# A change to a kernel

A Trainium2 kernel in raw Bass. Each change is traced through the code before it is run; then its result is given, and at the end why.

## The inputs

The reference program's inputs, by name, type and shape:

~~~text
x: float32 [16, 512, 256]
ctx_768: float32 [16, 1601, 192]
L0_xattn_Wq: float32 [256, 256]
L0_xattn_Wk: float32 [192, 256]
L0_xattn_Wv: float32 [192, 256]
L0_xattn_Wo: float32 [256, 256]
L0_xattn_bo: float32 [256]
L0_ffn_w_gate: float32 [704, 256]
L0_ffn_w_up: float32 [704, 256]
L0_ffn_w_down: float32 [256, 704]
~~~

## The kernel

This version passes the check below. Parts that the changes do not touch are left out, as marked.

~~~python
from contextlib import ExitStack
# ... lines 2 to 8 stand in the diff
AX_X = mybir.AxisListType.X
P = 128
HEADS, HEAD_DIM = 16, 16
PER_GROUP = 4
PHASES = HEADS // PER_GROUP
D = HEADS * HEAD_DIM
NQ = 512
QT = NQ // P
# ... lines 17 to 25 stand in the diff
EXPONENT_BITS = 0x7F800000
PIECES = 4
POST_AT = [
    [3, 8, 10, 11, 15, 16, 18, 21, 24, 25, 26, 29, 29, 34],
    [24, 28, 30, 34, 36, 36, 38, 38, 41, 42, 45, 50, 52, 53],
# ... lines 31 to 48 left out
    half = 2 * key_tiles
    at = {}
# ... lines 51 to 97 left out
        for h, event in zip(PRE_AT, pre, strict=True):
# ... lines 99 to 106 left out
        self.heads_T = heads_T
        self.stats, self.mean_var, self.rstd = stats, mean_var, rstd
        self.xq, self.xq_grid, self.xq_small, self.xq_T = xq, xq_grid, xq_small, xq_T
        self.h, self.h_grid, self.h_small, self.h_T = h, h_grid, h_small, h_T
def build(nc, x, ctx_768, Wq, Wk, Wv, Wo, bo, w_gate, w_up, w_down, out):
    B = x.shape[0]
    NK, C = ctx_768.shape[1:]
    F = w_gate.shape[0]
    KEY_TILES = -(-NK // P)
    TAIL = NK - (KEY_TILES - 1) * P
    C1 = C - P
    FT = -(-F // P)
    FTAIL = F - (FT - 1) * P
    STEPS = PHASES * KEY_TILES
    KW = NK + NK % 2
    V1 = HEAD_DIM + 1
    assert B % 2 == 0 and B >= 4 and D == 2 * P and KEY_TILES == 13 and FT == 6
    def key_rows(m):
        return P if m < KEY_TILES - 1 else TAIL
    def chunk(c):
# ... lines 127 to 133 stand in the diff
    gate_w = [min(GW, F - j * GW) for j in range(-(-F // GW))]
    EVENTS = {kind: events(kind, KEY_TILES, len(gate_w)) for kind in ("first", "middle", "last", "tail")}
    PROLOGUE = [("load_ctx", 0), ("load_k",), ("load_x",), ("load_ctx", 1), ("load_q",), ("load_v",), ("load_o",),
                ("ctx_T", 0, 0), ("ctx_T", 0, 1), ("load_ctx", 2), ("ln1_stats",),
                ("ctx_T", 1, 0), ("ctx_T", 1, 1), ("load_ctx", 3), ("ln1_apply",),
                ("k_proj", 0, 0), ("ctx_T", 2, 0), ("ctx_T", 2, 1), ("k_proj", 0, 1), ("x_T", 0), ("x_T", 1),
                ("k_proj", 0, 2), ("ctx_T", 3, 0), ("ctx_T", 3, 1), ("q_proj", 0), ("k_proj", 0, 3)]
    assert CHUNKS == 4
    PROLOGUE += ([("stack", 0, j) for j in range(PER_GROUP)] + [("stack", 1, 0)] + [("bias",), ("q_proj", 1)]
                 + [("k_proj", 1, c) for c in range(CHUNKS)] + [("v_proj", n) for n in range(7)])
    EARLY = len(PROLOGUE) - 10
    def split_number(kind, event):
        name, half = event[:2]
        e = [("q_proj", half)] + [("k_proj", half, c) for c in range(CHUNKS)]
        if kind == "start":
            e = [e for e in PROLOGUE if e[0] in ("q_proj", "k_proj") and e[1] == half]
        return (CHUNKS + 1) * half + e.index(event)
# ... lines 151 to 156 left out
    R_START, R_FIRST, R_BODY = (len(ROUND[k]) for k in ("start", "first", "middle"))
    PIECE_RING, SCORE_RING = 3, 2
# ... lines 159 to 164 left out
        return event[0] in ("x_T", "ctx_T", "xq_T", "h_T", "w_T", "heads_out", "heads_T", "maxima", "bias")
# ... lines 166 to 178 left out
    def sequence(kind):
# ... lines 180 to 217 left out
        for g in range(PHASES):
# ... lines 219 to 234 left out
            for m, fill in enumerate(steps):
                upto = round(NPIECE * sum(window[:m + 1]) / sum(window)) if sum(window) else 0
                items = [(SCORE_PLACE[j], ("scores", g * KEY_TILES + m, j)) for j in range(PER_GROUP)]
                items += [((i + PIECE_SHIFT) / (upto - n), ("piece", (g + 1) % PHASES, n + i)) for i in range(upto - n)]
                total, done = sum(c for c, _ in fill) or 1, 0
                for c, item in fill:
                    items.append(((done + c / 2) / total, item))
                    done += c
                seq += [item for _, item in sorted(items, key=lambda t: t[0])]
# ... lines 244 to 251 stand in the diff
    def later(batch, n):
        return batch[0], batch[1] + n
    def at_start(batch):
        return batch[0] is None and batch[1] == 0
    def index(batch):
        return count(batch, 1, 0)
# ... lines 258 to 266 left out
        batch, k = round_number(kind, batch, event)
# ... lines 268 to 275 left out
    ctx = ExitStack()
    with ctx:
        def sb(name, shape, dt):
            return ctx.enter_context(nc.sbuf_tensor(name, shape, dt))
        def ps(name, shape, dt):
# ... lines 281 to 297 stand in the diff
        wq_sb = sb("wq_sb", [P, 2, D], F32)
        wo_sb = sb("wo_sb", [P, 2, D], F32)
        wk_sb = sb("wk_sb", [P, 2, D], F32)
        wv_sb = sb("wv_sb", [P, 2, D], F32)
        x_in = sb("x_in", [P, QT, D], F32)
# ... lines 303 to 316 stand in the diff
        stats2 = sb("stats2", [P, 6], F32)
# ... lines 318 to 324 stand in the diff
        h = sb("h", [P, 2, F], F32)
# ... lines 326 to 335 stand in the diff
        zero = sb("zero", [P, 1], F32)
        piece_ps = ps("piece_ps", [P, PIECE_RING, 512], F32)
        score_ps = ps("score_ps", [P, SCORE_RING, 512], F32)
        out_ps = ps("out_ps", [P, 512], F32)
        work_ps = ps("work", [P, 2, 512], F32)
        work_filled = sem("work_filled")
        work_drained = [sem(f"work_drained{i}") for i in range(2)]
        scores_ready = sem("scores_ready")
        probs_ready = sem("probs_ready")
        pv_done = sem("pv_done")
        group_taken = sem("group_taken")
# ... lines 347 to 353 stand in the diff
        resid_ready = sem("resid_ready")
        ln2_step = sem("ln2_step")
        ln2_rstd = sem("ln2_rstd")
        xq_step = sem("xq_step")
        xq_round = sem("xq_round")
        tanh_ready = sem("tanh_ready")
        silu_step = sem("silu_step")
        inv_ready = sem("inv_ready")
        h_step = sem("h_step")
        h_round = sem("h_round")
# ... lines 364 to 369 stand in the diff
        o_loaded = sem("o_loaded")
        ident_ready = sem("ident_ready")
        x_loaded = sem("x_loaded")
        resid_loaded = sem("resid_loaded")
        ctx_loaded = [sem(f"ctx_loaded{i}") for i in range(2)]
        w_loaded = [sem(f"w_loaded{i}") for i in range(2)]
# ... lines 376 to 382 stand in the diff
            n = 1
            for size in shape:
                n *= size
            ap = ap[:, first:first + n]
            return ap if len(shape) == 1 else ap.rearrange("p (a b) -> p a b", a=shape[0])
        def quarter(kind, t):
# ... lines 389 to 405 stand in the diff
            return work_drained[work_bank(kind, batch, event)], bank_rounds(kind, batch, event) + 1
        def run(eng, body):
            body("first", (None, 0))
            with eng.Fori(0, (B - 2) // 2) as i:
                body("middle", (i, 1))
                body("middle", (i, 2))
            body("last", (None, B - 1))
            body("tail", (None, B))
# ... lines 414 to 422 left out
        out_rows = out.rearrange("b (p t) d -> b p t d", t=QT)
        def resid_batch(kind, batch):
            return later(batch, -1)
# ... lines 426 to 430 left out
        def _(sp):
            def load_192(to, w):
                sp.dma_start(to[:, 0, :], w[0:P, :]).then_inc(kv_loaded, 16)
                sp.dma_start(to[P - C1:P, 1, :], w[P:C, :]).then_inc(kv_loaded, 16)
# ... lines 435 to 445 left out
            def handle(kind, batch, event):
# ... lines 447 to 454 left out
                elif name == "load_o":
                    sp.dma_start(wo_sb[:], Wo.rearrange("(k p) n -> p k n", p=P)).then_inc(o_loaded, 16)
                    sp.dma_start(bias_row, bo.rearrange("(a d) -> a d", a=1)).then_inc(o_loaded, 16)
                elif name == "load_x":
                    body_before_done(kind, batch, ("x_T", 1))
                    sp.dma_start(x_in[:], x_rows[index(nxt)]).then_inc(x_loaded, 16)
                elif name == "load_ctx":
                    c = event[1]
                    a, w = chunk(c)
                    if c >= 2:
                        sp.wait_ge(work_filled, rounds_until(kind, batch, ("ctx_T", c - 2, 1)))
# ... lines 466 to 472 left out
                    else:
                        sp.dma_start(ctx_in[0:w, c % 2, 0, :], ctx_768[index(nxt), a:a + w, :]
                                     ).then_inc(ctx_loaded[c % 2], 16)
                elif name == "load_resid":
                    if kind != "first":
                        sp.wait_ge(*drained(kind, batch, ("out_proj", QT - 1)))
                    sp.dma_start(resid[:], x_rows[index(batch)]).then_inc(resid_loaded, 16)
                elif name == "stack":
                    g, j = event[1:]
                    par = g % 2
# ... lines 483 to 511 stand in the diff
                if kind == "first":
                    sp.wait_ge(work_filled, rounds_until("start", None, start_event))
                elif kind != "start":
                    sp.wait_ge(scores_ready, count(batch, NSCORES * PHASES, 0))
# ... lines 516 to 518 left out
            load_w(1)
            def body(kind, batch):
                for _, es in sorted(EVENTS[kind].items()):
                    for e in es:
# ... lines 523 to 529 stand in the diff
                name = event[0]
                if name == "q_proj":
                    return [("x_T", 0), ("x_T", 1)]
                if name == "k_proj":
                    return [("ctx_T", event[2], 0), ("ctx_T", event[2], 1)]
                if name == "out_proj":
                    return [("heads_T", event[1])]
                if name == "heads_T":
                    return [("heads_out", PHASES - 1)]
# ... lines 539 to 543 left out
            def open_round(kind, batch, event):
                rounds = [round_number(kind, batch, e) for e in operands(event)]
                last = {(n * R_BODY + k) % 2: ((reg, n), k + 1) for (reg, n), k in rounds}
                (reg, n), k = round_number(kind, batch, event)
                last[(n * R_BODY + k) % 2] = (reg, n), k - 1
                for bank, ((reg, n), k) in sorted(last.items()):
# ... lines 550 to 552 left out
            def fill(kind, batch, event, part):
                nxt = (None, 0) if kind == "start" else later(batch, 1)
                old = later(batch, -1)
                name = event[0]
                work = work_ps[:, work_bank(kind, batch, event), :]
                if part == 0:
# ... lines 559 to 566 stand in the diff
                    for t in range(QT):
                        last = pe.transpose(work[:, t * P:(t + 1) * P], x_in[:, t, k * P:(k + 1) * P], ident[:])
                elif name == "ctx_T":
                    c, of = event[1:]
                    if kind == "start" and (c, of) == (0, 0):
                        pe.wait_ge(ident_ready, 2)
                    pe.wait_ge(ctx_loaded[c % 2], count(nxt, 32, 16 * (c // 2 + 1)))
                    a, w = chunk(c)
                    lo = 0 if of == 0 else C - P
                    for t in range(-(-w // P)):
                        r = min(P, w - t * P)
                        last = pe.transpose(work[:, t * P:t * P + r], ctx_in[0:r, c % 2, t, lo:lo + P], ident[0:r, 0:r])
                elif name == "q_proj":
# ... lines 580 to 582 left out
                    last = pe.matmul(work[:], wq_sb[:, part, e * P:(e + 1) * P], x_T[:, part, :],
                                     start=(part == 0), stop=(part == 1))
                elif name == "k_proj":
# ... lines 586 to 589 left out
                    if part == 0:
                        last = pe.matmul(work[:, 0:w], wk_sb[:, 0, e * P:(e + 1) * P], ctx_T[:, 0, a:a + w], start=True, stop=False)
                    else:
                        last = pe.matmul(work[:, 0:w], wk_sb[P - C1:P, 1, e * P:(e + 1) * P], ctx_T[P - C1:P, 1, a:a + w], start=False, stop=True)
                elif name == "v_proj":
                    m, u = 2 * event[1] + part, part
                    if kind == "start" and m == 0:
                        pe.wait_ge(kv_loaded, 4 * 16)
                    r, a = key_rows(m), m * P
                    pe.matmul(work[0:r, u * D:(u + 1) * D], ctx_T[:, 0, a:a + r], wv_sb[:, 0, :], start=True, stop=False)
# ... lines 600 to 607 stand in the diff
                    for t in range(QT):
                        last = pe.transpose(work[:, t * P:(t + 1) * P], group_out[:, t * P:(t + 1) * P], ident[:])
                elif name == "heads_T":
                    for k in range(2):
                        last = pe.transpose(work[:, k * P:(k + 1) * P], heads[:, old[1] % 2, event[1], k * P:(k + 1) * P], ident[:])
                elif name == "out_proj":
                    for k in range(2):
                        last = pe.matmul(work[:, 0:D], quarter(kind, event[1]).heads_T[:, k, :], wo_sb[:, k, :], start=(k == 0), stop=(k == 1))
                elif name == "xq_T":
                    pe.wait_ge(xq_round, count(old, 3 * QT, 3 * (event[1] + 1)))
                    for k in range(2):
                        last = pe.transpose(work[:, k * P:(k + 1) * P], quarter(kind, event[1]).xq[:, k * P:(k + 1) * P], ident[:])
                elif name == "gate_up":
# ... lines 621 to 623 left out
                    for k in range(2):
                        last = pe.matmul(work[:, u * GW:u * GW + w], quarter(kind, t).xq_T[:, k, :], wgu_T[:, k, u, j * GW:j * GW + w],
                                         start=(k == 0), stop=(k == 1))
                elif name == "h_T":
                    t, of = event[1:]
                    pe.wait_ge(h_round, count(old, 3 * QT, 3 * (t + 1)))
# ... lines 630 to 632 left out
                elif name == "down":
                    for c in range(2 * part, 2 * part + 2):
                        n = P if c < FT - 1 else FTAIL
                        last = pe.matmul(work[:, 0:D], quarter(kind, event[1]).h_T[0:n, c, :], wd_T[0:n, c, :], start=(c == 0), stop=(c == FT - 1))
                elif name == "w_T":
                    i, of = event[1:]
                    pe.wait_ge(w_round, 3 * (i + 1))
                    if i < 6:
                        rows = P if i < FT - 1 else FTAIL
                        for u in range(4):
                            last = pe.transpose(work[:, u * P:u * P + rows], h[0:rows, i % 2, u * P:(u + 1) * P], ident[0:rows, 0:rows])
                    else:
                        for c in range(4 * of, min(4 * of + 4, FT)):
                            n = P if c < FT - 1 else FTAIL
                            last = pe.transpose(work[0:n, (c % 4) * P:(c % 4 + 1) * P], h[:, i % 2, c * P:c * P + n], ident[:])
                if part == len(round_parts(event)) - 1:
                    last.then_inc(work_filled, 1)
            def scores(batch, g, m, j):
# ... lines 651 to 662 stand in the diff
                if m == 0:
                    if g or not at_start(batch):
                        pe.wait_ge(group_taken, count(batch, PHASES, g))
                for j in range(PER_GROUP):
                    last = pe.matmul(out_ps[32 * j:32 * j + V1, :], v_ones[0:r, batch[1] % 2, m, PER_GROUP * g + j, :],
                                     probs[0:r, step % 2, j, :], start=(m == 0), stop=(m == KEY_TILES - 1))
                last.then_inc(pv_done, 1)
            def piece(batch, g, n):
                par = g % 2
                j, t, c = n // (QT * PIECES), n // PIECES % QT, n % PIECES
                if t == 0 and c == 0:
                    pe.wait_ge(k_stacked[par][j], count(batch, 2 * KSTACKED, KSTACKED * (g // 2 + 1)))
# ... lines 675 to 683 stand in the diff
                        fill(kind, batch, *item)
                    elif what == "scores":
                        scores(*at_step(batch, item[0]), item[1])
                    elif what == "weighted":
# ... lines 688 to 693 left out
        def _(act):
            def handle(kind, batch, event):
                nxt = (None, 0) if kind == "start" else later(batch, 1)
                old = later(batch, -1)
# ... lines 698 to 701 left out
                this_drained = work_drained[work_bank(kind, batch, event)]
                act.wait_ge(work_filled, rounds_until(kind, batch, event))
                if name == "bias":
                    act.copy(bias[:], work[:, 0:D]).then_inc(this_drained, 1)
                elif name == "x_T":
                    act.copy(x_T[:, event[1], :], work[:]).then_inc(this_drained, 1)
                elif name == "ctx_T":
                    c, part = event[1:]
                    a, w = chunk(c)
# ... lines 711 to 732 stand in the diff
                    act.copy(quarter(kind, event[1]).xq_T, work[:, 0:D].rearrange("p (k t) -> p k t", k=2)).then_inc(this_drained, 1)
                elif name == "gate_up":
                    t, j = event[1:]
                    w, n = gate_w[j], len(gate_w)
                    if n * t + j >= 2:
                        act.wait_ge(silu_step, count(old, n * QT, n * t + j))
                    act.activation(tanh_g[:, (n * t + j) % 2, 0:w], work[:, 0:w], ACT.Tanh, scale=0.5).then_inc(tanh_ready, 1)
                elif name in ("h_T", "w_T"):
                    i, part = event[1:]
                    if name == "w_T" and i < 6:
                        rows = P if i < FT - 1 else FTAIL
                        act.copy(wgu_T[:, :, :, i * P:i * P + rows].rearrange("p k u r -> p u k r"),
                                 work[:].rearrange("p (u k r) -> p u k r", u=2, k=2)[:, :, :, 0:rows]).then_inc(this_drained, 1)
                        return
                    to = quarter(kind, i).h_T if name == "h_T" else wd_T[:, :, (i - 6) * P:(i - 5) * P]
                    if part == 0:
                        act.copy(to[:, 0:4, :], work[:].rearrange("p (c t) -> p c t", c=4)).then_inc(this_drained, 1)
                    else:
                        act.copy(to[:, 4, :], work[:, 0:P])
                        act.copy(to[0:FTAIL, 5, :], work[0:FTAIL, P:2 * P]).then_inc(this_drained, 1)
            def exp(batch, g, m, j):
                r, step = key_rows(m), g * KEY_TILES + m
                act.wait_ge(scores_ready, count(batch, NSCORES * PHASES, PER_GROUP * step + j + 1))
                if j == 0 and (not at_start(batch) or step >= 2):
                    act.wait_ge(pv_done, count(batch, STEPS, step - 1))
# ... lines 758 to 779 left out
        def _(dve):
# ... lines 781 to 793 left out
            def fp4_grid(src, grid, done, base):
                dve.wait_ge(done, base(5))
                dve.tensor_scalar(grid.bitcast(I32), src.bitcast(I32), EXPONENT_BITS, None, ALU.bitwise_and).then_inc(done, 1)
                dve.wait_ge(done, base(6))
                dve.tensor_scalar(grid, grid, 1.0, ROUNDER, ALU.max, ALU.mult).then_inc(done, 1)
            def handle(kind, batch, event):
# ... lines 800 to 802 left out
                if name in ROUNDS:
                    work = work_ps[:, work_bank(kind, batch, event), :]
                    this_drained = work_drained[work_bank(kind, batch, event)]
# ... lines 806 to 808 left out
                if name == "ln1_stats":
                    dve.wait_ge(x_loaded, count(nxt, 16, 16))
                    for t in range(QT):
                        last = dve.bn_stats(stats[:, t, :], x_in[:, t, :])
                    last.then_inc(ln1_step, 1)
                    dve.wait_ge(ln1_step, count(nxt, 3, 1))
                    dve.memset(pause[:], 0.0)
                    for t in range(QT):
                        last = dve.bn_aggr(mean_var[:, t, :], stats[:, t, :])
                    last.then_inc(ln1_step, 1)
                elif name == "ln1_apply":
                    dve.wait_ge(ln1_rstd, count(nxt, 2, 2))
                    for t in range(QT):
# ... lines 822 to 852 stand in the diff
                    filled()
                    v = work[:].rearrange("p (t j c) -> p t j c", t=QT, j=PER_GROUP)
                    dve.reciprocal(inv_sum[:], v[:, :, :, HEAD_DIM]).then_inc(inv_ready, 1)
                    dve.wait_ge(inv_ready, count(of, PHASES, g + 1))
                    w = PER_GROUP * HEAD_DIM
                    to = heads[:, of[1] % 2, :, g * w:(g + 1) * w].rearrange("p t (j c) -> p t j c", j=PER_GROUP)
                    dve.tensor_tensor(to, v[:, :, :, 0:HEAD_DIM],
                                      inv_sum[:].rearrange("p t (j o) -> p t j o", o=1).broadcast_to([P, QT, PER_GROUP, HEAD_DIM]),
                                      ALU.mult).then_inc(this_drained, 1)
                elif name == "out_proj":
# ... lines 863 to 868 stand in the diff
                    dve.wait_ge(ln2_step, count(old, 3 * QT, 3 * t + 1))
                    dve.memset(pause[:], 0.0)
                    dve.bn_aggr(q.mean_var, q.stats).then_inc(ln2_step, 1)
                elif name == "ln2_apply":
                    t = event[1]
                    dve.wait_ge(ln2_rstd, count(old, 2 * QT, 2 * (t + 1)))
                    dve.tensor_scalar(q.xq, x1[:, t, :], q.mean_var[:, 0:1], q.rstd, ALU.subtract, ALU.mult).then_inc(ln2_step, 1)
                    dve.wait_ge(ln2_step, count(old, 3 * QT, 3 * t + 3))
                    fp4_max(q.xq, q.xq_small, xq_step, lambda k: count(old, 7 * QT, 7 * t + k))
                elif name == "xq_scale":
                    base = (lambda k: count(old, 7 * QT, 7 * event[1] + k))
                    fp4_scale(q.xq, q.xq_small, xq_step, base)
                    fp4_grid(q.xq, q.xq_grid, xq_step, base)
                elif name == "gate_up":
                    t, j = event[1:]
                    w, n = gate_w[j], len(gate_w)
                    dve.wait_ge(tanh_ready, count(old, n * QT, n * t + j + 1))
                    half = (n * t + j) % 2
                    dve.scalar_tensor_tensor(out=tanh_g[:, half, 0:w], in0=tanh_g[:, half, 0:w], scalar=1.0, in1=work[:, 0:w],
                                             op0=ALU.add, op1=ALU.mult).then_inc(silu_step, 1)
                    dve.wait_ge(silu_step, count(old, n * QT, n * t + j + 1))
                    dve.scalar_tensor_tensor(out=q.h[:, j * GW:j * GW + w], in0=tanh_g[:, half, 0:w], scalar=0.5,
                                             in1=work[:, GW:GW + w], op0=ALU.mult, op1=ALU.mult).then_inc(this_drained, 1)
# ... lines 892 to 902 left out
                elif name in ("w_max", "w_scale", "w_grid"):
                    i = event[1]
                    base = (lambda k: 7 * i + k)
                    src = w_view(i)
                    small = h_small[0:src.shape[0], :, 0:src.shape[1] // BLOCK]
                    if name == "w_max":
# ... lines 909 to 912 left out
                        fp4_max(src, small, w_step, base)
                    elif name == "w_scale":
                        fp4_scale(src, small, w_step, base)
                    else:
                        fp4_grid(src, h_grid[0:src.shape[0], 0:src.shape[1]], w_step, base)
# ... lines 918 to 937 stand in the diff
                    if what == "piece":
                        reduce_piece(next_groups_batch(kind, batch, item[0]), *item)
# ... lines 940 to 947 stand in the diff
                    elif what == "round" and item[1] == len(round_parts(item[0])) - 1:
                        drain = item[0]
                if drain:
                    handle(kind, batch, drain)
# ... lines 952 to 954 left out
        def _(pool):
            pool.memset(ident[:], 0.0).then_inc(ident_ready, 1)
            pool.wait_ge(ident_ready, 1)
            pool.affine_select(out=ident[:], in_=ident[:], compare_op=ALU.not_equal, fill=1.0, base=0,
                               pattern=[[-1, P]], channel_multiplier=1).then_inc(ident_ready, 1)
# ... lines 960 to 971 stand in the diff
                pool.wait_ge(done, base(1))
                pool.tensor_tensor(src, src, grid, ALU.subtract).then_inc(done, 1)
                pool.wait_ge(done, base(2))
                n = src.shape[1] // BLOCK
                pool.tensor_tensor(fp4_blocks(src), fp4_blocks(src), over_block(scale, n), ALU.mult).then_inc(done, 1)
            def handle(kind, batch, event):
                nxt = (None, 0) if kind == "start" else later(batch, 1)
                old = later(batch, -1)
                name = event[0]
                if name in ("out_proj", "xq_scale", "h_grid"):
                    q = quarter(kind, event[1])
                if name == "ln1_stats":
                    pool.wait_ge(ln1_step, count(nxt, 3, 2))
                    pool.tensor_tensor(rstd[:], mean_var[:, :, 1], eps[:], ALU.add).then_inc(ln1_rstd, 1)
                    pool.wait_ge(ln1_rstd, count(nxt, 2, 1))
                    pool.tensor_tensor(rstd[:], rstd[:], minus_half[:], ALU.pow).then_inc(ln1_rstd, 1)
                elif name in ("q_proj", "k_proj"):
                    half = event[1]
                    if name == "q_proj":
                        n, a, w, parts = split_number(kind, event), 0, NQ, q_parts
# ... lines 992 to 1001 stand in the diff
                                       ALU.add).then_inc(resid_ready, 1)
                elif name == "out_proj":
                    t = event[1]
                    pool.wait_ge(ln2_step, count(old, 3 * QT, 3 * t + 2))
                    pool.tensor_tensor(q.rstd, q.mean_var[:, 1:2], eps[:, 0:1], ALU.add).then_inc(ln2_rstd, 1)
                    pool.wait_ge(ln2_rstd, count(old, 2 * QT, 2 * t + 1))
                    pool.tensor_tensor(q.rstd, q.rstd, minus_half[:, 0:1], ALU.pow).then_inc(ln2_rstd, 1)
                elif name == "xq_scale":
                    t = event[1]
                    fp4_round(q.xq, q.xq_grid, q.xq_small[:, 1, :], xq_step, count(old, 7 * QT, 7 * (t + 1)),
# ... lines 1012 to 1046 left out
~~~

## The check

Each version is built for the chip and then run in the instruction-level simulator with its race detector on. The run must end, and the outputs must be finite and agree with the reference within bounds. A version can fail by a data race, a semaphore race, a deadlock, NaN or inf, wrong values, a read of memory that it has not written, or a refusal by the build. The simulator fills memory that was never written with NaN and refuses most reads of bytes that still belong to an earlier tile.

## Change 1, to the kernel above

~~~diff
--- before.py
+++ after.py
@@ -2,7 +2,7 @@
 import concourse.bass as bass
 from concourse import mybir
 F32 = mybir.dt.float32
-BF16 = mybir.dt.bfloat16
+F32R = mybir.dt.float32r
 I32 = mybir.dt.int32
 ALU = mybir.AluOpType
 ACT = mybir.ActivationFunctionType
@@ -17,9 +17,11 @@
 BLOCK = 16
 LN_EPS = 1e-5
 SCORE_SCALE = HEAD_DIM ** -0.5
-STACK = [(0, 0), (0, 1), (0, 2), (1, 0), (1, 1), (2, 0)]
+STACK = [(0, 0), (0, 1), (1, 0)]
 SROWS = len(STACK) * HEAD_DIM
-SHIFT = 3
+SHIFT = 2
+HALF = P // 2
+PAIRS = PER_GROUP + 1
 TINY = 1e-12
 BELOW_TIE = 1.0 - 2.0 ** -22
 ROUNDER = 1.5 * 2.0 ** 22
@@ -127,7 +129,8 @@
         a = c * NQ
         return a, min(NQ, NK - a)
     CHUNKS = -(-NK // NQ)
-    piece_at = [NK * c // PIECES for c in range(PIECES + 1)]
+    PIECE_W = NK // PIECES // 2 * 2
+    piece_at = [(PIECE_W * c, PIECE_W * (c + 1)) for c in range(PIECES - 1)] + [(NK - (NK - PIECE_W * (PIECES - 1) + 1) // 2 * 2, NK)]
     NSCORES = PER_GROUP * KEY_TILES
     NPIECE = PER_GROUP * QT * PIECES
     GW = 256
@@ -244,8 +247,10 @@
                 n = upto
         return seq
     SEQUENCE = {k: sequence(k) for k in ("start", "first", "middle", "last", "tail")}
-    def slot(g, j):
-        return PER_GROUP if j == 0 and g >= 2 else j
+    def place(g, j):
+        half = j % 2 if g % 2 == 0 else 1 - j % 2
+        pair = PAIRS - 1 if j == 0 and g >= 2 else g % 2 * 2 + j // 2
+        return half, pair
     def count(batch, per, k):
         reg, n = batch
         return n * per + k if reg is None else reg * (2 * per) + (n * per + k)
@@ -281,17 +286,16 @@
             return ctx.enter_context(nc.psum_tensor(name, shape, dt))
         def sem(name):
             return ctx.enter_context(nc.semaphore(name))
-        k_stack = sb("k_stack", [SROWS + SHIFT, 2, PER_GROUP + 1, KW], BF16)
-        q_stack = sb("q_stack", [SROWS + SHIFT, 2, PER_GROUP + 1, NQ], BF16)
-        k_parts = sb("k_parts", [P, 2, 3, KW], BF16)
-        q_parts = sb("q_parts", [P, 2, 3, NQ], BF16)
+        k_stack = sb("k_stack", [P, PAIRS, KW], F32R)
+        q_stack = sb("q_stack", [P, PAIRS, NQ], F32R)
+        k_parts = sb("k_parts", [P, 2, 2, KW], F32)
+        q_parts = sb("q_parts", [P, 2, 2, NQ], F32)
         v_ones = sb("v_ones", [P, 2, KEY_TILES, HEADS, V1], F32)
         probs = sb("probs", [P, 2, PER_GROUP, NQ], F32)
         piece_max = sb("piece_max", [P, PER_GROUP * QT, PIECES], F32)
         neg_max = sb("neg_max", [P, PER_GROUP * QT], F32)
-        neg_rest = sb("neg_rest", [P, PER_GROUP * QT], F32)
-        neg_parts = sb("neg_parts", [P, P // (PER_GROUP * QT), PER_GROUP * QT], BF16)
-        neg_rows = sb("neg_rows", [SHIFT * PER_GROUP * QT, P], BF16)
+        neg_parts = sb("neg_parts", [P, P // (SHIFT * QT), SHIFT, QT], F32)
+        neg_rows = sb("neg_rows", [SHIFT * PER_GROUP * QT, P], F32)
         group_out = sb("group_out", [P, NQ], F32)
         inv_sum = sb("inv_sum", [P, QT, PER_GROUP], F32)
         heads = sb("heads", [P, 2, QT, D], F32)
@@ -303,14 +307,12 @@
         x_T = sb("x_T", [P, 2, NQ], F32)
         ctx_in = sb("ctx_in", [P, 2, 4, C], F32)
         ctx_T = sb("ctx_T", [P, 2, KW], F32)
-        rest = sb("rest", [P, 2, NQ], F32)
         stats = sb("stats", [P, QT, 6], F32)
         mean_var = sb("mean_var", [P, QT, 2], F32)
         rstd = sb("rstd", [P, QT], F32)
         wgu_T = sb("wgu_T", [P, 2, 2, F], F32)
         wd_T = sb("wd_T", [P, FT, D], F32)
         bias = sb("bias", [P, D], F32)
-        ones_row = sb("ones_row", [1, P], F32)
         resid = sb("resid", [P, QT, D], F32)
         heads_T = sb("heads_T", [P, 2, P], F32)
         x1 = sb("x1", [P, QT, D], F32)
@@ -318,7 +320,6 @@
         mean_var2 = sb("mean_var2", [P, 2], F32)
         rstd2 = sb("rstd2", [P, 1], F32)
         xq = sb("xq", [P, D], F32)
-        xq_grid = sb("xq_grid", [P, D], F32)
         xq_small = sb("xq_small", [P, 3, D // BLOCK], F32)
         xq_T = sb("xq_T", [P, 2, P], F32)
         tanh_g = sb("tanh_g", [P, 2, GW], F32)
@@ -326,10 +327,9 @@
         h_grid = sb("h_grid", [P, F], F32)
         h_small = sb("h_small", [P, 3, F // BLOCK], F32)
         h_T = sb("h_T", [P, FT, P], F32)
-        y = sb("y", [P, 2, D], F32)
         bias_row = resid[0:1, 0, :]
+        ones_row = heads_T[0:1, 0, :]
         ident = sb("ident", [P, P], F32)
-        ident16 = sb("ident16", [P, P], BF16)
         minus_half = sb("minus_half", [P, QT], F32)
         eps = sb("eps", [P, QT], F32)
         pause = sb("pause", [P, 1], F32)
@@ -347,7 +347,6 @@
         pieces_ready = sem("pieces_ready")
         pieces_max = sem("pieces_max")
         shift_step = sem("shift_step")
-        part0_ready = sem("part0_ready")
         split_step = sem("split_step")
         ln1_step = sem("ln1_step")
         ln1_rstd = sem("ln1_rstd")
@@ -364,6 +363,7 @@
         w_step = sem("w_step")
         w_round = sem("w_round")
         const_ready = sem("const_ready")
+        ones_ready = sem("ones_ready")
         cleared = sem("cleared")
         kv_loaded = sem("kv_loaded")
         q_loaded = sem("q_loaded")
@@ -376,7 +376,7 @@
         k_stacked = [[sem(f"k_stacked{i}_{j}") for j in range(PER_GROUP)] for i in range(2)]
         q_stacked = [[sem(f"q_stacked{i}_{j}") for j in range(PER_GROUP)] for i in range(2)]
         shift_loaded = [sem(f"shift_loaded{i}") for i in range(2)]
-        y_free = [sem(f"y_free{i}") for i in range(2)]
+        x1_free = [sem(f"x1_free{i}") for i in range(2)]
         KSTACKED = 16 * len(STACK)
         block = ctx.enter_context(nc.Block())
         def flat(ap, first, *shape):
@@ -389,17 +389,17 @@
             if kind != "tail":
                 return Quarter(
                     heads_T=heads_T[:], stats=stats2[:], mean_var=mean_var2[:], rstd=rstd2[:],
-                    xq=xq[:], xq_grid=xq_grid[:], xq_small=xq_small[:], xq_T=xq_T[:],
+                    xq=xq[:], xq_grid=h_grid[:, 0:D], xq_small=xq_small[:], xq_T=xq_T[:],
                     h=h[:, t % 2, :], h_grid=h_grid[:], h_small=h_small[:], h_T=h_T[:])
             old_probs = probs[:].rearrange("p s j q -> p (s j q)")
             old_v = v_ones[:, B % 2].rearrange("p m h v -> p (m h v)")
-            old_rest = rest[:].rearrange("p s q -> p (s q)")
+            old_parts = k_parts[:, 0, 0, :]
             small, big = 3 * D // BLOCK, 3 * F // BLOCK
             return Quarter(
                 heads_T=ctx_T[:, :, (QT + t) * P:(QT + t + 1) * P], xq_T=ctx_T[:, :, t * P:(t + 1) * P],
                 stats=stats[:, t, :], mean_var=mean_var[:, t, :], rstd=rstd[:, t:t + 1],
                 xq=x_in[:, t, :], xq_grid=x_T[:, t // 2, t % 2 * D:(t % 2 + 1) * D],
-                xq_small=flat(old_rest, t * small, 3, D // BLOCK), h_small=flat(old_rest, QT * small + t * big, 3, F // BLOCK),
+                xq_small=flat(old_parts, t * small, 3, D // BLOCK), h_small=flat(old_parts, QT * small + t * big, 3, F // BLOCK),
                 h=flat(old_v, t * F, F), h_grid=flat(old_probs, t * F, F),
                 h_T=h_T[:] if t % 2 else flat(old_probs, QT * F, FT, P))
         def drained(kind, batch, event):
@@ -483,29 +483,32 @@
                     now = -1 if kind == "start" else (g - (2 if j == 0 else 1)) % PHASES
                     of = batch if g > now >= 0 else nxt
                     half, first = g // 2, g % 2 * PER_GROUP
+                    row_half, pair = place(g, j)
+                    if kind == "start" and j == 0:
+                        sp.wait_ge(ones_ready, 2 * (g + 1))
                     if j == 0 and g % 2 == 0:
                         parts_split(of, half)
                     if j == 1 and kind != "start" and (kind != "first" or g != 1):
                         sp.wait_ge(scores_ready, count(batch, NSCORES * PHASES, NSCORES * now))
                     rows = slice((first + j) * HEAD_DIM, (first + j + 1) * HEAD_DIM)
                     for n, (qp, kp) in enumerate(STACK):
-                        to = slice(n * HEAD_DIM, (n + 1) * HEAD_DIM)
-                        sp.dma_start(q_stack[to, par, slot(g, j), :], q_parts[rows, half, qp, :]).then_inc(q_stacked[par][j], 16)
-                        sp.dma_start(k_stack[to, par, slot(g, j), 0:NK], k_parts[rows, half, kp, 0:NK]).then_inc(k_stacked[par][j], 16)
+                        to = slice(row_half * HALF + n * HEAD_DIM, row_half * HALF + (n + 1) * HEAD_DIM)
+                        sp.dma_start(q_stack[to, pair, :].bitcast(F32), q_parts[rows, half, qp, :]).then_inc(q_stacked[par][j], 16)
+                        sp.dma_start(k_stack[to, pair, 0:NK].bitcast(F32), k_parts[rows, half, kp, 0:NK]).then_inc(k_stacked[par][j], 16)
                 elif name == "maxima":
                     g = event[1]
                     sp.wait_ge(*drained(kind, batch, event))
-                    for n in range(SHIFT):
-                        r = PER_GROUP * QT
-                        first = slot(g, 0) // PER_GROUP
-                        sp.dma_start(q_stack[SROWS + n:SROWS + n + 1, g % 2, first:first + PER_GROUP, :].rearrange("o j (t c) -> o (j t) c", c=P),
-                                     neg_rows[n * r:(n + 1) * r, :]).then_inc(shift_loaded[g % 2], 16)
+                    for j in range(PER_GROUP):
+                        row_half, pair = place(g, j)
+                        to = slice(row_half * HALF + SROWS, row_half * HALF + SROWS + SHIFT)
+                        sp.dma_start(q_stack[to, pair, :].bitcast(F32).rearrange("n (t c) -> n t c", c=P),
+                                     neg_rows[j * SHIFT * QT:(j + 1) * SHIFT * QT, :]).then_inc(shift_loaded[g % 2], 16)
                 elif name == "w_T" and event[1] + 2 < 8 and (event[1] < 6 or event[2] == 1):
                     load_w(event[1] + 2)
                 elif name == "down":
                     t = event[1]
                     sp.wait_ge(*drained(kind, batch, event))
-                    sp.dma_start(out_rows[index(resid_batch(kind, batch)), :, t, :], y[:, t % 2, :]).then_inc(y_free[t % 2], 16)
+                    sp.dma_start(out_rows[index(resid_batch(kind, batch)), :, t, :], x1[:, t, :]).then_inc(x1_free[t % 2], 16)
             def parts_split(of, half):
                 sp.wait_ge(split_step, count(of, 4 * (CHUNKS + 1), 2 * (CHUNKS + 1) * (half + 1)))
             def body_before_done(kind, batch, start_event):
@@ -523,7 +526,7 @@
                         handle(kind, batch, e)
             run(sp, body)
             for n in range(2):
-                sp.wait_ge(y_free[n], 16 * (B * QT // 2 + 1))
+                sp.wait_ge(x1_free[n], 16 * (B * QT // 2 + 2))
         @block.tensor
         def _(pe):
             def operands(event):
@@ -559,8 +562,8 @@
                     open_round(kind, batch, event)
                 if name == "bias":
                     pe.wait_ge(o_loaded, 2 * 16)
-                    pe.wait_ge(const_ready, 7)
-                    last = pe.matmul(work[:, 0:D], ones_row[:], bias_row, start=True, stop=True)
+                    pe.wait_ge(const_ready, 5)
+                    last = pe.matmul(work[:, 0:D], ones_row, bias_row, start=True, stop=True)
                 elif name == "x_T":
                     k = event[1]
                     pe.wait_ge(ln1_step, count(nxt, 3, 3))
@@ -600,8 +603,8 @@
                     last = pe.matmul(work[0:r, u * D:(u + 1) * D], ctx_T[P - C1:P, 1, a:a + r], wv_sb[P - C1:P, 1, :], start=False, stop=True)
                 elif name == "maxima":
                     g = event[1]
-                    pe.wait_ge(shift_step, count(nxt if g == 0 else batch, 5 * PHASES, 5 * (g + 1)))
-                    last = pe.transpose(work[:, 0:P // 2].bitcast(BF16), neg_parts[:].rearrange("p s r -> p (s r)"), ident16[:])
+                    pe.wait_ge(shift_step, count(nxt if g == 0 else batch, 3 * PHASES, 3 * (g + 1)))
+                    last = pe.transpose(work[:, 0:P], neg_parts[:].rearrange("p j n t -> p (j n t)"), ident[:])
                 elif name == "heads_out":
                     g = event[1]
                     pe.wait_ge(group_taken, count(old if g == PHASES - 1 else batch, PHASES, g + 1))
@@ -651,12 +654,14 @@
                 par, r, n = g % 2, key_rows(m), PER_GROUP * m + j
                 if n == 0:
                     if g == 0 and at_start(batch):
-                        pe.wait_ge(cleared, 2 + PER_GROUP + 1)
-                    pe.wait_ge(shift_loaded[par], count(batch, 96, 48 * (g // 2 + 1)))
+                        pe.wait_ge(cleared, 2)
+                    pe.wait_ge(shift_loaded[par], count(batch, 128, 64 * (g // 2 + 1)))
                 if not at_start(batch) or g or n >= SCORE_RING:
                     pe.wait_ge(probs_ready, count(batch, NSCORES * PHASES, NSCORES * g + banks_free(n, SCORE_RING, NSCORES)))
-                pe.matmul(score_ps[0:r, n % SCORE_RING, :], k_stack[:, par, slot(g, j), m * P:m * P + r],
-                          q_stack[:, par, slot(g, j), :], start=True, stop=True).then_inc(scores_ready, 1)
+                half, pair = place(g, j)
+                rows = slice(half * HALF, half * HALF + SROWS + SHIFT)
+                pe.matmul(score_ps[0:r, n % SCORE_RING, :], k_stack[rows, pair, m * P:m * P + r],
+                          q_stack[rows, pair, :], start=True, stop=True).then_inc(scores_ready, 1)
             def weighted(batch, g, m):
                 r, step = key_rows(m), g * KEY_TILES + m
                 pe.wait_ge(probs_ready, count(batch, NSCORES * PHASES, PER_GROUP * (step + 1)))
@@ -675,9 +680,11 @@
                     pe.wait_ge(q_stacked[par][j], count(batch, 2 * KSTACKED, KSTACKED * (g // 2 + 1)))
                 if not at_start(batch) or g or n >= PIECE_RING:
                     pe.wait_ge(pieces_max, count(batch, PHASES * NPIECE, g * NPIECE + banks_free(n, PIECE_RING, NPIECE)))
-                lo, hi = piece_at[c], piece_at[c + 1]
-                pe.matmul(piece_ps[:, n % PIECE_RING, 0:hi - lo], q_stack[0:SROWS, par, slot(g, j), t * P:(t + 1) * P],
-                          k_stack[0:SROWS, par, slot(g, j), lo:hi], start=True, stop=True).then_inc(pieces_ready, 1)
+                lo, hi = piece_at[c]
+                half, pair = place(g, j)
+                rows = slice(half * HALF, half * HALF + SROWS)
+                pe.matmul(piece_ps[:, n % PIECE_RING, 0:hi - lo], q_stack[rows, pair, t * P:(t + 1) * P],
+                          k_stack[rows, pair, lo:hi], start=True, stop=True).then_inc(pieces_ready, 1)
             def body(kind, batch):
                 for what, *item in SEQUENCE[kind]:
                     if what == "round":
@@ -711,22 +718,22 @@
                     lo = 0 if part == 0 else P - C1
                     act.copy(ctx_T[lo:P, part, a:a + w], work[lo:P, 0:w]).then_inc(this_drained, 1)
                 elif name == "q_proj":
-                    act.copy(q_parts[:, event[1], 0, :], work[:]).then_inc(part0_ready, 1)
+                    act.copy(q_parts[:, event[1], 1, :], work[:]).then_inc(this_drained, 1)
                 elif name == "k_proj":
                     e, c = event[1:]
                     a, w = chunk(c)
-                    act.copy(k_parts[:, e, 0, a:a + w], work[:, 0:w]).then_inc(part0_ready, 1)
+                    act.copy(k_parts[:, e, 1, a:a + w], work[:, 0:w]).then_inc(this_drained, 1)
                 elif name == "v_proj":
                     m = 2 * event[1]
                     n = min(2, KEY_TILES - m)
                     r = key_rows(m)
                     if kind == "start" and m == 0:
-                        act.wait_ge(const_ready, 7)
+                        act.wait_ge(const_ready, 5)
                     act.copy(v_ones[0:r, nxt[1] % 2, m:m + n, :, 0:HEAD_DIM],
                              work[0:r, 0:n * D].rearrange("p (m h d) -> p m h d", m=n, h=HEADS)).then_inc(this_drained, 1)
                 elif name == "maxima":
                     n = SHIFT * PER_GROUP * QT
-                    act.copy(neg_rows[:], work[0:n, 0:P // 2].bitcast(BF16)).then_inc(this_drained, 1)
+                    act.copy(neg_rows[:], work[0:n, 0:P]).then_inc(this_drained, 1)
                 elif name == "heads_T":
                     act.copy(quarter(kind, event[1]).heads_T, work[:, 0:D].rearrange("p (k t) -> p k t", k=2)).then_inc(this_drained, 1)
                 elif name == "xq_T":
@@ -822,31 +829,19 @@
                         last = dve.tensor_scalar(x_in[:, t, :], x_in[:, t, :], mean_var[:, t, 0:1], rstd[:, t:t + 1],
                                                  ALU.subtract, ALU.mult)
                     last.then_inc(ln1_step, 1)
-                elif name in ("q_proj", "k_proj"):
-                    half = event[1]
-                    if name == "q_proj":
-                        n, a, w, parts = split_number(kind, event), 0, NQ, q_parts
-                    else:
-                        n, (a, w), parts = split_number(kind, event), chunk(event[2]), k_parts
-                    dve.wait_ge(part0_ready, count(nxt, 2 * (CHUNKS + 1), n + 1))
-                    if not (kind == "start" and n < 2):
-                        dve.wait_ge(split_step, count(nxt, 4 * (CHUNKS + 1), 2 * n - 2))
-                    dve.tensor_tensor(rest[:, n % 2, 0:w], work[:, 0:w], parts[:, half, 0, a:a + w],
-                                      ALU.subtract).then_inc(this_drained, 1)
+                    if kind == "start":
+                        write_ones()
                 elif name == "max_parts":
                     g = event[1]
                     of = nxt if g == 0 else batch
-                    step = (lambda k: count(of, 5 * PHASES, 5 * g + k))
+                    step = (lambda k: count(of, 3 * PHASES, 3 * g + k))
                     dve.wait_ge(pieces_max, count(of, PHASES * NPIECE, NPIECE * (g + 1)))
                     dve.tensor_reduce(neg_max[:], piece_max[:], AX_X, ALU.max, negate=True).then_inc(shift_step, 1)
                     dve.wait_ge(shift_step, step(1))
-                    dve.tensor_copy(neg_parts[:, 0, :], neg_max[:]).then_inc(shift_step, 1)
+                    by_head = neg_max[:].rearrange("p (j t) -> p j t", j=PER_GROUP)
+                    dve.tensor_copy(neg_parts[:, 0:PER_GROUP, 0, :].bitcast(F32R), by_head).then_inc(shift_step, 1)
                     dve.wait_ge(shift_step, step(2))
-                    dve.tensor_tensor(neg_rest[:], neg_max[:], neg_parts[:, 0, :], ALU.subtract).then_inc(shift_step, 1)
-                    dve.wait_ge(shift_step, step(3))
-                    dve.tensor_copy(neg_parts[:, 1, :], neg_rest[:]).then_inc(shift_step, 1)
-                    dve.wait_ge(shift_step, step(4))
-                    dve.tensor_tensor(neg_parts[:, 2, :], neg_rest[:], neg_parts[:, 1, :], ALU.subtract).then_inc(shift_step, 1)
+                    dve.tensor_tensor(neg_parts[:, 0:PER_GROUP, 1, :].bitcast(F32R), by_head, neg_parts[:, 0:PER_GROUP, 0, :], ALU.subtract).then_inc(shift_step, 1)
                 elif name == "heads_out":
                     g = event[1]
                     of = old if g == PHASES - 1 else batch
@@ -863,6 +858,7 @@
                     t = event[1]
                     filled()
                     dve.wait_ge(resid_ready, count(old, 1, 1))
+                    dve.wait_ge(x1_free[t % 2], count(old, 32, 16 * (t // 2 + 1)))
                     dve.tensor_tensor(x1[:, t, :], work[:, 0:D], resid[:, t, :], ALU.add).then_inc(this_drained, 1)
                     dve.wait_ge(*drained(kind, batch, event))
                     dve.bn_stats(q.stats, x1[:, t, :]).then_inc(ln2_step, 1)
@@ -918,20 +914,22 @@
                 elif name == "down":
                     t = event[1]
                     filled()
-                    dve.wait_ge(y_free[t % 2], count(old, 32, 16 * (t // 2 + 1)))
-                    dve.tensor_tensor(y[:, t % 2, :], work[:, 0:D], x1[:, t, :], ALU.add).then_inc(this_drained, 1)
+                    dve.tensor_tensor(x1[:, t, :], work[:, 0:D], x1[:, t, :], ALU.add).then_inc(this_drained, 1)
             def reduce_piece(batch, g, n):
                 j, t, c = n // (QT * PIECES), n // PIECES % QT, n % PIECES
-                row = (slot(g, j) - slot(g, 0) // PER_GROUP) * QT + t
+                row = j * QT + t
                 dve.wait_ge(pieces_ready, count(batch, PHASES * NPIECE, g * NPIECE + n + 1))
-                dve.tensor_reduce(piece_max[:, row, c:c + 1], piece_ps[:, n % PIECE_RING, 0:piece_at[c + 1] - piece_at[c]],
+                dve.tensor_reduce(piece_max[:, row, c:c + 1], piece_ps[:, n % PIECE_RING, 0:piece_at[c][1] - piece_at[c][0]],
                                   AX_X, ALU.max).then_inc(pieces_max, 1)
+            def write_ones():
+                for pairs in (slice(0, 2), slice(2, PAIRS)):
+                    for row_half in range(2):
+                        to = slice(row_half * HALF + HALF // 2, (row_half + 1) * HALF)
+                        dve.memset(k_stack[to, pairs, :].bitcast(F32), 1.0).then_inc(ones_ready, 1)
             dve.memset(out_ps[:], 0.0).then_inc(cleared, 1)
             dve.memset(neg_parts[:], 0.0).then_inc(cleared, 1)
             for n in range(2):
-                dve.memset(y[:, n, :], 0.0).then_inc(y_free[n], 16)
-            def write_ones(n):
-                dve.memset(k_stack[SROWS:SROWS + SHIFT, :, n, :], 1.0).then_inc(cleared, 1)
+                dve.memset(x1[:, n, :], 0.0).then_inc(x1_free[n], 32)
             def body(kind, batch):
                 drain = None
                 for what, *item in SEQUENCE[kind]:
@@ -940,8 +938,6 @@
                     if drain and (what == "piece" or  what == "event" and item[0][0] not in ROUNDS
                                   or what == "round" and item[1] == 0):
                         handle(kind, batch, drain)
-                        if kind == "start" and drain[:2] in (("k_proj", 0), ("q_proj", 0)):
-                            write_ones(split_number(kind, drain))
                         drain = None
                     if what == "event" and item[0][0] not in ROUNDS:
                         handle(kind, batch, item[0])
@@ -960,12 +956,9 @@
             pool.memset(minus_half[:], -0.5).then_inc(const_ready, 1)
             pool.memset(eps[:], LN_EPS).then_inc(const_ready, 1)
             pool.memset(zero[:], 0.0).then_inc(const_ready, 1)
-            pool.memset(ones_row[:], 1.0).then_inc(const_ready, 1)
-            pool.memset(ident16[:], 0.0).then_inc(const_ready, 1)
+            pool.memset(ones_row, 1.0).then_inc(const_ready, 1)
             pool.memset(v_ones[:, :, :, :, HEAD_DIM:V1], 1.0).then_inc(const_ready, 1)
-            pool.wait_ge(const_ready, 6)
-            pool.affine_select(out=ident16[:], in_=ident16[:], compare_op=ALU.not_equal, fill=1.0, base=0,
-                               pattern=[[-1, P]], channel_multiplier=1).then_inc(const_ready, 1)
+            pool.wait_ge(const_ready, 5)
             def fp4_round(src, grid, scale, ready, total, done, base):
                 pool.wait_ge(ready, total)
                 pool.tensor_tensor(src, src, grid, ALU.add).then_inc(done, 1)
@@ -992,10 +985,11 @@
                     else:
                         n, (a, w), parts = split_number(kind, event), chunk(event[2]), k_parts
                     pool.wait_ge(*drained(kind, batch, event))
-                    pool.tensor_tensor(parts[:, half, 1, a:a + w], rest[:, n % 2, 0:w], zero[:].broadcast_to([P, w]), ALU.add).then_inc(split_step, 1)
+                    pool.tensor_tensor(parts[:, half, 0, a:a + w].bitcast(F32R), parts[:, half, 1, a:a + w],
+                                       zero[:].broadcast_to([P, w]), ALU.add).then_inc(split_step, 1)
                     pool.wait_ge(split_step, count(nxt, 4 * (CHUNKS + 1), 2 * n + 1))
-                    pool.tensor_tensor(parts[:, half, 2, a:a + w], rest[:, n % 2, 0:w], parts[:, half, 1, a:a + w],
-                                       ALU.subtract).then_inc(split_step, 1)
+                    pool.tensor_tensor(parts[:, half, 1, a:a + w].bitcast(F32R), parts[:, half, 1, a:a + w],
+                                       parts[:, half, 0, a:a + w], ALU.subtract).then_inc(split_step, 1)
                 elif name == "add_bias":
                     pool.wait_ge(resid_loaded, count(batch, 16, 16))
                     pool.tensor_tensor(resid[:], resid[:], bias[:].rearrange("p (o d) -> p o d", o=1).broadcast_to([P, QT, D]),
~~~

### Trace

1. Hunks in order.
 - Constants: BF16 becomes F32R; STACK has 3 pairs, so SROWS=48; SHIFT=2; HALF=64; PAIRS=5.
 - `piece_at` becomes even-width (lo, hi) pairs. `place` replaces `slot`.
 - Stacks become `[128, 5, KW]` and `[128, 5, NQ]` F32R; parts become two F32 pieces. `rest`, `neg_rest`, `ident16`, `y` and `xq_grid` go; `ones_row` aliases `heads_T`, and `xq_grid` aliases `h_grid`.
 - `part0_ready` goes; `ones_ready` comes; `y_free` becomes `x1_free`. Tail scratch moves to `k_parts[:, 0, 0, :]`.
 - SP: stack and shift DMAs, output from `x1`. PE: new row slices, fp32 transpose, counts 3 and 64. ACT: copies into part 1. DVE: split step removed, `max_parts` shortened, `down` in place, `write_ones`. Pool: constants and split.

2. Space per partition. The stacks keep 20*KW and 20*NQ bytes. Parts grow by 4*KW+2048. Removed: rest 4096, y 2048, xq_grid 1024, ones_row 512, ident16 256, neg_rest 64; neg_parts and neg_rows add 256 each. With KW at most 1664 the net growth is at most 1216 bytes. The total is not formed here.

3. Stack places. Even g uses pairs 0 and 1, odd g pairs 2 and 3, with j alternating halves. g=2, j=0 takes (half 0, pair 4); g=3, j=0 takes (half 1, pair 4). g=0, j=0 is (0, 0) and g=1, j=0 is (1, 2). No two live heads of one parity coincide. Row slices are 0:50 and 64:114, so operands start at partitions 0 or 64. Do two row tiles share a PSUM bank at once? Scores alternate `n % SCORE_RING`, and reuse waits on `probs_ready`; pieces wait on `pieces_max`. Both waits stand before the matmul.

4. Ones rows. `write_ones` memsets partitions 32:64 and 96:128, first pairs 0:2, then 2:5, four increments in all. Rows 32:48 are also stack rows. SP waits `ones_ready, 2 * (g + 1)` at stack (0,0) and (1,0): values 2 and 4. Later stack DMAs follow on SP. PE reads rows 48:50 only after pieces waited `k_stacked`, which is after SP's wait, so dropping five `cleared` increments leaves an order.

5. Constants. Increments to `const_ready` are minus_half, eps, zero, ones_row and v_ones: 5. The waits say 5. `ones_row` is partition 0 of `heads_T`; ACT writes heads_T only for a later round, after `work_filled`, and the bias matmul precedes it on PE.

6. Split. ACT writes part 1 and increments `this_drained`; Pool waits for it, writes part 0 rounded, waits `2 * n + 1`, then overwrites part 1 with the remainder. Two `split_step` increments per split, 4*(CHUNKS+1) per batch, agree with `parts_split`. DVE's removed waits guarded only `rest`, which is gone.

7. Maxima. `neg_parts` is `[P, 16, 2, 4]`; flattened row is j*8+n*4+t. The transpose gives 32 useful rows, and ACT copies rows 0:32. Each head's DMA takes rows j*8 to j*8+8 onto `[2, 4, 128]`, in n, t order. Four DMAs give 64 per group, two groups per parity per batch: 128. PE waits for the whole 64. `shift_step` increments three times per group; waits 1, 2, 3 agree. Whether `dma_start` accepts `[2, 4, 128]` against `[8, 128]` is not shown; element counts agree, but the former pairing differed only by a unit dimension.

8. Pieces. Each width is even and at most about 416 columns, below one bank. The last piece may overlap its neighbour by one column, harmless for a maximum.

9. Aliased `h_grid`. Could DVE write xq_grid of quarter 1 while Pool reads h_grid of quarter 0? DVE's `ln2_apply` waits `ln2_rstd`, which Pool produces in its out_proj event. The POST_AT rows suggest quarter 0's h steps near 24–26 and quarter 1's out_proj near 28, but the event names are left out. Within a quarter, `xq_round` leads through PE to gate_up before h_grid. No conflict shown.

10. Tail scratch. 4*(48+3*F/16) is at most 768 elements, inside KW. Earlier stack DMAs from `k_parts` half 0 were awaited through `k_stacked` by pieces, whose results DVE reduced.

11. `x1_free`. Initially each parity gets 32. Batch b's `down` DMAs add 16 for t=0 and 16 for t=2 on `x1_free[0]`. `out_proj` of quarter t waits `count(old, 32, 16 * (t // 2 + 1))`: 16 and 32 for b=0, 48 and 64 for b=1, 80 and 96 for b=2. The final wait is 16*(2B+2). By totals these agree.

12. Which increments can meet 48? For b=1, t=0 it should be batch 0's t=0 output: 32+16. Is that DMA known complete before batch 0's t=2 DMA is issued on the same semaphore? The old `down` closed that with `dve.wait_ge(y_free[t % 2], count(old, 32, 16 * (t // 2 + 1)))`: the t=2 add, and hence its DMA, came after the t=0 DMA had finished. That wait is removed. The new SP code waits only `drained(kind, batch, event)`, the DVE add, then issues.

13. Does another wait replace it? Batch 0's out_proj t=2 waits `x1_free[0] >= 32`, met by the memset alone, so it never reaches the t=0 DMA. No other printed line waits on `x1_free` before the end. So no wait on `x1_free` keeps the t=0 and t=2 DMAs of one batch from being in flight together with one counter. If they were, eight engine increments of each would reach 48 with neither transfer whole. The DMA page of the Trainium skill states that completion is not FIFO per issuing engine and asks for one semaphore per in-flight slot, exactly for this mixture of increments.

14. The same question stands at 64: no wait on `x1_free` shows batch 0's t=2 DMA finished before batch 1's t=0 DMA adds to the same semaphore, if that down precedes out_proj 2. If it were unfinished, the value could be met by the wrong transfer, and DVE would overwrite `x1[:, t, :]` while it is being stored. Time separation in practice is long, so values would probably still agree.

15. Weighing: buffers, counts and row places trace clean. The strongest suspect is the threshold on `x1_free[0]` (and likewise `[1]`), which two DMAs could meet if they are unordered, first at batch 1's out_proj 0. A detector over unordered increments would be expected to report it as a semaphore race, ahead of the possible overwrite. Lesser risks are a build refusal over float32r operands or the shift DMA shape. The forecast is a semaphore race.

Verdict before the run: it fails with a semaphore race (chance of passing: 30 in 100).

### Result

The version passed the check. It also gave the right result on a Trainium2 chip.

## Why change 1 passed

A near version failed with a data race:

~~~text
RaceCondition: Serialization hazard (Pool instruction with Q7 core 2 writing SBUF partitions 32-47 then Pool instruction with Q7 core 0 writing SBUF partitions 32-47): the earlier instruction is Pool instruction #12 and engine Pool is only synchronized with Pool instructions through #5 when the current instruction issues; two Q7 cores both reading, or both writing, the same 16 SBUF partitions at the same time can corrupt data and hang the Pool engine (seen on trn2 hardware). Make the Pool engine wait for the earlier instruction's completion before it issues the current one.
Earlier instruction:
[cut]
~~~

From that version to this one (the hunks that bear on the fault; 2 others are left out):

~~~diff
--- before.py
+++ after.py
@@ -485,6 +485,6 @@
                     half, first = g // 2, g % 2 * PER_GROUP
                     row_half, pair = place(g, j)
-                    if kind == "start" and g == j == 0:
-                        sp.wait_ge(ones_ready, 2)
+                    if kind == "start" and j == 0:
+                        sp.wait_ge(ones_ready, 2 * (g + 1))
                     if j == 0 and g % 2 == 0:
                         parts_split(of, half)
@@ -830,4 +830,6 @@
                                                  ALU.subtract, ALU.mult)
                     last.then_inc(ln1_step, 1)
+                    if kind == "start":
+                        write_ones()
                 elif name == "max_parts":
                     g = event[1]
@@ -920,4 +922,9 @@
                 dve.tensor_reduce(piece_max[:, row, c:c + 1], piece_ps[:, n % PIECE_RING, 0:piece_at[c][1] - piece_at[c][0]],
                                   AX_X, ALU.max).then_inc(pieces_max, 1)
+            def write_ones():
+                for pairs in (slice(0, 2), slice(2, PAIRS)):
+                    for row_half in range(2):
+                        to = slice(row_half * HALF + HALF // 2, (row_half + 1) * HALF)
+                        dve.memset(k_stack[to, pairs, :].bitcast(F32), 1.0).then_inc(ones_ready, 1)
             dve.memset(out_ps[:], 0.0).then_inc(cleared, 1)
             dve.memset(neg_parts[:], 0.0).then_inc(cleared, 1)
@@ -952,7 +959,5 @@
             pool.memset(ones_row, 1.0).then_inc(const_ready, 1)
             pool.memset(v_ones[:, :, :, :, HEAD_DIM:V1], 1.0).then_inc(const_ready, 1)
-            for row_half in range(2):
-                to = slice(row_half * HALF + HALF // 2, (row_half + 1) * HALF)
-                pool.memset(k_stack[to, :, :].bitcast(F32), 1.0).then_inc(ones_ready, 1)
+            pool.wait_ge(const_ready, 5)
             def fp4_round(src, grid, scale, ready, total, done, base):
                 pool.wait_ge(ready, total)
~~~

The easiest break was the ones rows of `k_stack`. The memsets that fill them start at partitions 32 and 96, and the near version ran these on Pool with `pool.memset(k_stack[to, :, :].bitcast(F32), 1.0)`, with no wait after the earlier memsets.

Pool's cores are counted from the operand's start partition. In an operand starting at 0, core 2 writes partitions 32–47; in the slice starting at 32, core 0 writes them. The message names those two cores and partitions. The later instruction is likely the `row_half` 0 memset; instruction #12 is likely the `v_ones` memset just above it. The rule comes from the message; the Trainium skill's GPSIMD page adds that consecutive Pool instructions are no barrier between cores.

The passing version writes these rows on DVE in `write_ones`, and the printed Pool operands in the changed lines start at partition 0. `pool.wait_ge(const_ready, 5)` also waits for the constants.

Four memsets raise `ones_ready`: two for pairs 0:2, two for pairs 2:5. SP's `2 * (g + 1)` asks for 2 before group 0 and 4 before group 1, so no stack DMA lands under a later memset.

The trace in hindsight. Step 15 went wrong in its forecast. Step 15 expected the checker to report that `x1_free[0]` could reach 48 through two output DMAs. The run did not. No wait on `x1_free` orders those DMAs, and the trace assumed without evidence that nothing else does. Likely other waits do: PE's pieces wait for the full counts of stack DMAs that SP issues between the two stores, and SP waits on `scores_ready` before the second; no run shows that.

The DMA page of the Trainium skill still says completion is not FIFO per issuing engine. So SP's issue order alone does not order the two stores; the chip run gave the right result.

The totals in step 11 do hold: batch 1's first quarter needs 32+16, its own row's previous store.

Step 6 is false where it says that DVE's removed waits guarded only `rest`. The `part0_ready` wait ordered DVE's read of part 0 after ACT's copy; it could go because that read is gone too.

Step 4 checked `write_ones` for counts but never asked why memsets starting at partitions 32 and 96 sit on DVE. Step 5 did not discuss the Pool wait left after the `v_ones` memset. Those lines show the risk that was closed.

To carry over. When a Pool write starts at a partition other than 0, count its cores from that start and look for a completion wait after earlier Pool instructions on the same partitions. Keep a chip-level doubt about shared DMA semaphores separate from a forecast of what the checker reports.
